# A change to a kernel

A Trainium2 kernel in raw Bass. Each change is traced through the code before it is run; then its result is given, and at the end why.

## The inputs

From the reference program:

~~~python
kernel_name = 'mk_cond_resid_d2_seqx_r2_a6ed5a'
_drawn_inputs = setup_inputs
def setup_inputs(seed: int=0):
    np.random.seed(seed)
    _w = jnp.asarray
    def _rec_inputs():
        import jax
        import jax.numpy as jnp
        _rk = jax.random.key(seed)
        x = -0.0003929 + 0.9999 * jax.random.normal(jax.random.fold_in(_rk, 1), (2, 2048, 512), jnp.float32)
        _lenS = 2048 - jax.random.randint(jax.random.fold_in(_rk, 7), (2,), 0, max(1, 2048 // 4) + 1, jnp.int32)
        _lenS2 = 2048 - jax.random.randint(jax.random.fold_in(_rk, 8), (2,), 0, max(1, 2048 // 4) + 1, jnp.int32)
        cond_1024 = jax.random.uniform(jax.random.fold_in(_rk, 11), (2, 512), jnp.float32, 0.0, 0.999994)
        _validS = jnp.arange(2048)[None, :] < _lenS[:, None]
        _validS2 = jnp.arange(2048)[None, :] < _lenS2[:, None]
        _causal = jnp.tril(jnp.ones((2048, 2048), dtype=bool))
        mask_SxS_bk0 = jnp.logical_not(jnp.broadcast_to(_validS[0:1, :], (2048, 2048)))
        return (x, cond_1024, mask_SxS_bk0)
    x, cond_1024, mask_SxS_bk0 = _rec_inputs()
    def _L0_cond_setup():
        import jax, jax.numpy as jnp
        import numpy as np
        DT = 0.001
        T_SUBSTEPS = 4
        key = jax.random.key(seed)
        k1, k2 = jax.random.split(key)
        inputs = jax.random.normal(k1, (32, 256, 512), dtype=jnp.float32)
        initial_state = jax.random.uniform(k2, (32, 512), dtype=jnp.float32)
        return {'inputs': inputs, 'initial_state': initial_state}
    _L0_cond_all = _L0_cond_setup()
    _L0_cond_in = {k: v for k, v in _L0_cond_all.items() if k in ()}
    del _L0_cond_all
    def _L1_cond_setup():
        import jax, jax.numpy as jnp
        import numpy as np
        B, T, D, H = (2, 1024, 512, 16)
        E = D // H
        key = jax.random.key(seed)
        ks = jax.random.split(key, 7)
        s = 1.0 / np.sqrt(D)
        return {'x': jax.random.normal(ks[0], (B, T, D), dtype=jnp.float32), 't': jax.random.normal(ks[1], (B, D), dtype=jnp.float32), 'mask': jnp.tril(jnp.ones((T, T), dtype=bool)), 'Wq': jax.random.normal(ks[2], (D, D), dtype=jnp.float32) * s, 'Wk': jax.random.normal(ks[3], (D, D), dtype=jnp.float32) * s, 'Wv': jax.random.normal(ks[4], (D, D), dtype=jnp.float32) * s, 'Wt': jax.random.normal(ks[5], (D, D), dtype=jnp.float32) * s, 'Wo': jax.random.normal(ks[6], (D, D), dtype=jnp.float32) * s}
    _L1_cond_all = _L1_cond_setup()
    _L1_cond_in = {k: v for k, v in _L1_cond_all.items() if k in ('Wq', 'Wk', 'Wv', 'Wt', 'Wo')}
    del _L1_cond_all
    return {'x': x, 'cond_1024': cond_1024, 'mask_SxS_bk0': mask_SxS_bk0, 'L1_cond_Wq': _L1_cond_in['Wq'], 'L1_cond_Wk': _L1_cond_in['Wk'], 'L1_cond_Wv': _L1_cond_in['Wv'], 'L1_cond_Wt': _L1_cond_in['Wt'], 'L1_cond_Wo': _L1_cond_in['Wo']}
def setup_inputs(seed=0):
    import zlib
    import numpy as np
    out = dict(_drawn_inputs(seed))
    spreads = {}
    factors = {}
    for name, (base, spread) in spreads.items():
        noise = np.random.default_rng([zlib.crc32(name.encode()), seed]).standard_normal(out[name].shape)
        drawn = base * np.exp(spread * noise) if base else spread * noise
        out[name] = jnp.asarray(drawn.astype(out[name].dtype))
    for name, factor in factors.items():
        out[name] = (out[name] * factor).astype(out[name].dtype)
    return out
~~~

## The kernel

This version passes the check below. Parts that the changes do not touch are left out, as marked.

~~~python
import concourse.bass as bass
from concourse import mybir
from contextlib import ExitStack
def spiking_residual_attention(nc, x, cond, mask, wq, wk, wv, wt, wo, out, FORCE=None):
    fp32 = mybir.dt.float32
    i32 = mybir.dt.int32
    u8 = mybir.dt.uint8
    ALU = mybir.AluOpType
    ACT = mybir.ActivationFunctionType
    AX = mybir.AxisListType.X
    B, SEQ, D = x.shape
    H = 16
    E = D // H
    P = 128
    G = D // P
    SUB = 4
    CHUNK = 512
    NC = SEQ // CHUNK
    TPC = CHUNK // P
    NT = SEQ // P
    HG = P // E
    SLAB = 32
    SLOTS = NC + 2
    DT = 0.001
    PER_SPIKE = 999.99993896484375
    SCALE = float(E) ** -0.5
    NEG = -3.4028234663852886e38
    ARENA = 12970
# ... lines 29 to 32 left out
    mask_words = mask.rearrange("(p r) s -> p (r s)", p=P).bitcast(i32)
    row0_words = mask[0:1, :].bitcast(i32)
    def w_rows(w):
        return w.rearrange("(j p) d -> p j d", p=P)
    ctx = ExitStack()
    with ctx:
        def sb(name, shape, dt=fp32):
            return ctx.enter_context(nc.sbuf_tensor(name, shape, dt))
        def pb(name):
            return ctx.enter_context(nc.psum_tensor(name, [P, 512], fp32))
        def sem(name):
            return ctx.enter_context(nc.semaphore(name))
        xn = sb("xn", [P, B * NT, D])
        xT = sb("xT", [P, SLOTS, G, CHUNK])
        wk_sb = sb("wk_sb", [P, G, D])
# ... lines 48 to 55 left out
        U = sb("U", [P, G, B, SLAB])
# ... lines 57 to 82 left out
        vpre = sb("vpre", [P, G])
        nvlt = sb("nvlt", [P, G])
        vstar = sb("vstar", [P, G])
        spk = sb("spk", [P, G])
# ... lines 87 to 93 left out
        def cut(n, fresh=False):
            if fresh:
                at[0] = 0
            at[0] += n
            assert at[0] <= ARENA
            return arena[:, at[0] - n:at[0]]
        rate2 = cut(G * 2 * CHUNK, True).rearrange("p (g n) -> p g n", g=G)
        PATH = 2 * CHUNK + 2
        path = cut(G * PATH).rearrange("p (g n) -> p g n", g=G)
        late = path[:, :, 0:2 * CHUNK]
        left = cut(CHUNK + 1)
        spikes = cut(G * CHUNK).rearrange("p (g n) -> p g n", g=G)
# ... lines 106 to 110 left out
        row0 = orow.bitcast(i32)
# ... lines 112 to 116 left out
        masks = xn[:, NT:2 * NT, :].rearrange("p t d -> p (t d)").bitcast(i32)
# ... lines 118 to 120 left out
        pAP = pb("pAP")
        pY = pb("pY")
        pS = pb("pS")
        pM = pb("pM")
# ... lines 125 to 127 left out
        ps_w = pM[:, 152:216].rearrange("p (k h) -> p k h", k=G)
        ps_rows = pM[:, 0:P]
        ps_cols = pM[:, P:2 * P].rearrange("p (j h) -> p j h", j=G)
        ps_comb = pM[:, 256:384].rearrange("p (k h) -> p k h", k=G)
        ps_mrow = pM[0:1, 384:512]
        ps_mcol = pAP[:, 384:385]
        ps_tot = pAP[:, 385:386]
        ps_bad = pAP[:, 386:387]
        def chunk_slot(b, c):
            return (b * NC + c) % SLOTS
        USE_WT, USE_WQ, USE_WV, USE_WO = 0, G, 2 * G, 3 * G + TPC
        def use_back(k):
            return 3 * G if k == 0 else 4 * G + k * TPC
        def hm_b():
            return headmask[:, 0:HG].unsqueeze(1).to_broadcast([P, G, HG])
        def hm_slab():
            return headmask[:, :].unsqueeze(1).to_broadcast([P, G, SLAB])
        def pe_transpose_tile(dst, src):
            for i, s in enumerate(src):
                last = nc.tensor.transpose(dst[:, i * P:(i + 1) * P], s, ident[:, :])
            return last
        def slab(i):
            return slice(i * SLAB, (i + 1) * SLAB)
        def pe_A(b, slot):
            for g in range(G):
                for t in range(TPC):
                    last = nc.tensor.matmul(pAP[slab(t), 0:P], U[:, g, b, :], xT[:, slot, g, t * P:(t + 1) * P],
                                            start=(g == 0), stop=(g == G - 1))
            return last
        def pe_Y(b, c, par):
            for t in range(TPC):
                last = nc.tensor.matmul(pY[slab(t), :], A_sb[:, par, t, :], xn[:, b * NT + c * TPC + t, :],
                                        start=(c == 0), stop=(c == NC - 1), skip_group_check=True)
            return last
        def pe_combine(by):
            for k in range(G):
                last = nc.tensor.matmul(ps_comb[:, k, :], rows[:, k * P:(k + 1) * P], by, start=True, stop=True)
            return last
        def pe_heads(wT):
            for k in range(G):
                for j in range(G):
                    last = nc.tensor.matmul(ps_rows[slab(j), :], vec[:, k, j, :], wT[:, k, j * P:(j + 1) * P],
                                            start=(k == 0), stop=(k == G - 1))
            return last
        def pe_w():
            for j in range(G):
                last = nc.tensor.matmul(pY[slab(j), :], qsel[:, j, :], wk_sb[:, j, :], start=True, stop=True)
            return last
        def pe_scores(b):
            for g in range(G):
                for c in range(NC):
                    last = nc.tensor.matmul(pS[slab(c), :], w_sb[:, g, :], xT[:, chunk_slot(b, c), g, :],
                                            start=(g == 0), stop=(g == G - 1))
            return last
        def pe_z(b):
            for t in range(TPC):
                for c in range(NC):
                    last = nc.tensor.matmul(pS[slab(c), :], pT[:, t, slab(c)], xn[:, b * NT + c * TPC + t, :],
                                            start=(t == 0), stop=(t == TPC - 1))
            return last
# ... lines 188 to 194 left out
        s_xin = [sem(f"s_xin{i}") for i in range(B * NC)]
        s_wt = sem("s_wt")
        s_wq = sem("s_wq")
        s_wk = sem("s_wk")
        s_wv = sem("s_wv")
        s_wo = sem("s_wo")
        s_mask = sem("s_mask")
        s_mrow = sem("s_mrow")
        s_out = sem("s_out")
        s_pin = sem("s_pin")
        s_rate = sem("s_rate")
        s_xT = sem("s_xT")
        s_tp = sem("s_tp")
# ... lines 208 to 210 left out
        s_x1T = sem("s_x1T")
# ... lines 212 to 238 left out
        s_tot = sem("s_tot")
# ... lines 240 to 254 left out
        s_cnt = sem("s_cnt")
        s_hot = sem("s_hot")
        s_rs = sem("s_rs")
        s_rst = sem("s_rst")
        s_late = sem("s_late")
        s_spk = sem("s_spk")
        s_yp = sem("s_yp")
        s_orow = sem("s_orow")
        s_add = sem("s_add")
        s_add2 = sem("s_add2")
        s_xor = sem("s_xor")
        s_xs = sem("s_xs")
        s_gd = sem("s_gd")
        s_vd = sem("s_vd")
        s_dve = sem("s_dve")
        s_badp = sem("s_badp")
        UNITS = B * NC * G
        with nc.Block() as block:
            @block.sync
            def _(sp):
                def load_x(b, c):
                    sp.dma_start(xn[:, b * NT + c * TPC:b * NT + (c + 1) * TPC, :],
                                 x_t[b, :, c * TPC:(c + 1) * TPC, :]).then_inc(s_xin[b * NC + c], 16)
                sp.dma_start(cond_rows, cond.rearrange("b (g p) -> (b g) p", p=P)).then_inc(s_cond, 16)
                load_x(0, 0)
                sp.dma_start(wstage, w_rows(wt)).then_inc(s_wt, 16)
                sp.dma_start(wq_sb, w_rows(wq)).then_inc(s_wq, 16)
                load_x(0, 1)
                sp.dma_start(row0, row0_words.to_broadcast([P, SEQ // 4])).then_inc(s_mrow, 16)
                for c in range(NC):
                    sp.dma_start(mask0[slab(c), :], mask[0:1, c * CHUNK:(c + 1) * CHUNK]
                                 .to_broadcast([SLAB, CHUNK])).then_inc(s_mrow, 16)
                sp.dma_start(wk_sb[:, :, :], w_rows(wk)).then_inc(s_wk, 16)
                sp.dma_start(masks, mask_words).then_inc(s_mask, 16)
                load_x(0, 2)
                load_x(0, 3)
                sp.wait_ge(s_bk, USE_WT + G)
                sp.dma_start(wstage, w_rows(wv)).then_inc(s_wv, 16)
                sp.wait_ge(s_bk, USE_WV + G)
                sp.dma_start(wstage, w_rows(wo)).then_inc(s_wo, 16)
                sp.wait_ge(s_xs, 1)
                for c in range(NC):
# ... lines 297 to 308 left out
            def _(pool):
                nc.gpsimd.memset(ident[:, :], 0.0).then_inc(s_const, 1)
                pool.wait_ge(s_const, 1)
                nc.gpsimd.affine_select(out=ident[:, :], in_=ident[:, :], compare_op=ALU.not_equal, fill=1.0,
                                        base=0, pattern=[[-1, P]], channel_multiplier=1).then_inc(s_const, 1)
                nc.gpsimd.memset(ones[:, :], 1.0).then_inc(s_const, 1)
                nc.gpsimd.iota(left_ii, pattern=[[-1, CHUNK + 1]], base=CHUNK, channel_multiplier=0).then_inc(s_iota, 1)
                pool.wait_ge(s_iota, 1)
                nc.gpsimd.tensor_copy(left, left_ii).then_inc(s_steps, 1)
                nc.gpsimd.memset(headmask[:, :], 0.0)
                nc.gpsimd.memset(U[:, :, :, :], 0.0)
                nc.gpsimd.memset(vec[:, :, :, :], 0.0)
                nc.gpsimd.memset(below1[:, :], -BELOW1)
                nc.gpsimd.memset(w_sb[:, :, :], 0.0).then_inc(s_const, 1)
                pool.wait_ge(s_const, 4)
                nc.gpsimd.memset(headmask[:, 0:HG], 1.0).then_inc(s_const, 1)
                pool.wait_ge(s_const, 5)
                nc.gpsimd.affine_select(out=headmask[:, 0:HG], in_=headmask[:, 0:HG], compare_op=ALU.is_ge, fill=0.0,
                                        base=0, pattern=[[-E, HG]], channel_multiplier=1).then_inc(s_const, 1)
                pool.wait_ge(s_const, 6)
                nc.gpsimd.affine_select(out=headmask[:, 0:HG], in_=headmask[:, 0:HG], compare_op=ALU.is_gt, fill=0.0,
                                        base=E, pattern=[[E, HG]], channel_multiplier=-1).then_inc(s_const, 1)
                def fill(b):
                    if b == 0:
                        pool.wait_ge(s_condT, 1)
                    else:
                        pool.wait_ge(s_pp, b)
                    nc.gpsimd.memset(prob, NEG).then_inc(s_neg, 1)
                def add_rows(b):
                    pool.wait_ge(s_orow, b + 1)
                    for t in range(NT):
                        if b == 0 or t % 2 == 0:
                            nc.gpsimd.tensor_tensor(xn[:, b * NT + t, :], xn[:, b * NT + t, :], orow,
                                                    ALU.add).then_inc(s_add, 1)
                def unit_rates(b, c):
                    for g in range(G):
                        u = (b * NC + c) * G + g
                        pool.wait_ge(s_hot, u + 1)
                        nc.gpsimd.tensor_tensor(spikes[:, g, :], spikes[:, g, :], rate2[:, g, 0:2 * CHUNK:2],
                                                ALU.mult).then_inc(s_rs, 1)
                def unit_spikes(b, c):
                    for g in range(G):
                        u = (b * NC + c) * G + g
                        pool.wait_ge(s_xT, u + 1)
                        pool.wait_ge(s_spk, u + 1)
                        xs = xT[:, chunk_slot(b, c), g, :]
                        nc.gpsimd.tensor_tensor(xs, xs, spikes[:, g, :], ALU.add).then_inc(s_x1T, 1)
                fill(0)
                for b in range(B):
                    for c in range(NC):
                        unit_rates(b, c)
                        unit_spikes(b, c)
                        if (b, c) == (1, 2):
                            fill(1)
                add_rows(0)
                add_rows(1)
            @block.scalar
            def _(act):
                def bank_evict(use, dst):
                    act.wait_ge(s_bk, use + 1)
                    nc.scalar.copy(dst, pbk[use % 2][:, :]).then_inc(s_bkout, 1)
                def weight_evict(dst, use):
                    for k in range(G):
                        bank_evict(use + k, dst[:, k, :])
                def unit_evict(b, c):
                    for g in range(G):
                        u = (b * NC + c) * G + g
                        act.wait_ge(s_pin, u + 1)
                        if u >= G:
                            act.wait_ge(s_late, u - G + 1)
                            act.wait_ge(s_rs, u - G + 1)
                        nc.scalar.activation(rate2[:, g, :].rearrange("p (n two) -> p n two", two=2),
                                             pin[u % 2][:, :].unsqueeze(2).to_broadcast([P, CHUNK, 2]),
                                             ACT.Relu, scale=DT).then_inc(s_rate, 1)
                        if g == 0 and b * NC + c == SLOTS:
                            act.wait_ge(s_sp, 1)
                        if g == 0 and b * NC + c == SLOTS - 3:
                            act.wait_ge(s_tp, 1)
                        nc.scalar.copy(xT[:, chunk_slot(b, c), g, :], pin[u % 2][:, :]).then_inc(s_xT, 1)
                act.wait_ge(s_const, 5)
                def unit_count(b, c):
                    for g in range(G):
                        u = (b * NC + c) * G + g
                        act.wait_ge(s_path, u + 1)
                        if u:
                            act.wait_ge(s_cnt, u)
                        nc.scalar.activation(above, path[:, g, 3:PATH:2], ACT.Relu, bias=below1[:, :]).then_inc(s_abv, 1)
                        act.wait_ge(s_abv, u + 1)
                        nc.scalar.activation(above, above, ACT.Sign,
                                             accum_out=cnt[:, (b * NC + c) % 2, g:g + 1]).then_inc(s_cnt, 1)
                def unit_rstar(b, c):
                    for g in range(G):
                        u = (b * NC + c) * G + g
                        act.wait_ge(s_rs, u + 1)
                        act.wait_ge(s_cnt, u - g + G)
                        if u:
                            act.wait_ge(s_rst, u)
                        nc.scalar.activation(above, spikes[:, g, :], ACT.Copy,
                                             accum_out=rstar[:, b * NC + c, g:g + 1]).then_inc(s_rst, 1)
                def back_evict(b, c):
                    for t in range(TPC):
                        bank_evict(use_back(b * NC + c) + t, xn[:, b * NT + c * TPC + t, :])
                def A_evict(b, c):
                    n = b * NC + c
                    act.wait_ge(s_Ar, n + 1)
                    nc.scalar.copy(A_rows[:, :], pAP[:, 0:P]).then_inc(s_Are, 1)
                    act.wait_ge(s_Ap, n + 1)
                    if n >= 2:
                        act.wait_ge(s_Yc, n - 1)
                    nc.scalar.copy(A_sb[:, n % 2, :, :], pAP[:, P:2 * P].rearrange("p (t h) -> p t h", t=TPC)
                                   ).then_inc(s_A, 1)
                def by_group(x):
                    return x.rearrange("p k (j h) -> p k j h", j=G)
                def mid_y(b):
                    act.wait_ge(s_Yc, NC * (b + 1))
                    nc.scalar.copy(rows[:, :], pY[:, :]).then_inc(s_Ye, 1)
                    act.wait_ge(s_yc, b + 1)
                    nc.scalar.copy(vec[:, :, :, 0:HG], by_group(ps_comb[:, :, 0:H])).then_inc(s_y, 1)
                    act.wait_ge(s_qp, b + 1)
                    nc.scalar.copy(he_rows[:, :], ps_rows).then_inc(s_qe, 1)
                def mid_w(b):
                    act.wait_ge(s_wp, b + 1)
                    nc.scalar.mul(rows[:, :], pY[:, :], SCALE).then_inc(s_wr, 1)
                    act.wait_ge(s_wtr, b + 1)
                    nc.scalar.copy(by_group(w_sb[:, :, 0:H]), pS[:, :].rearrange(
                        "p (k j h) -> p k j h", k=G, j=G)[:, :, :, 0:HG]).then_inc(s_w, 1)
                def mid_exp(b):
                    act.wait_ge(s_mx, b + 1)
                    nc.scalar.activation(prob, prob, ACT.Exp, bias=nmx[:, :],
                                         accum_out=psum_rows[:, :]).then_inc(s_ex, 1)
                    act.wait_ge(s_pp, b + 1)
                    nc.scalar.copy(pT[:, :, :], pY[:, :].rearrange("p (t n) -> p t n", t=TPC)).then_inc(s_pT, 1)
                def mid_part(b):
                    act.wait_ge(s_mb, b + 1)
                    nc.scalar.activation(part[:, :], ps_mcol, ACT.Exp, bias=mx[:, :], scale=-1.0).then_inc(s_f, 1)
                def mid_z(b):
                    act.wait_ge(s_zp, b + 1)
                    nc.scalar.copy(rows[:, :], pS[:, :]).then_inc(s_ze, 1)
                    act.wait_ge(s_zc, b + 1)
                    nc.scalar.copy(vec[:, :, :, 0:HG], by_group(ps_comb[:, :, 0:H])).then_inc(s_z, 1)
                    act.wait_ge(s_op, b + 1)
                    nc.scalar.copy(he_rows[:, :], ps_rows).then_inc(s_oe, 1)
                def mid_row(b):
                    act.wait_ge(s_yp, b + 1)
                    if b:
                        act.wait_ge(s_add, NT)
                    nc.scalar.copy(orow, pS[:, :]).then_inc(s_orow, 1)
                act.wait_ge(s_condT, 1)
                cols = pM[:, 0:B * G].rearrange("p (b g) -> p b g", b=B)
                nc.scalar.copy(vinit[:, :, :], cols).then_inc(s_vinit, 1)
                nc.scalar.copy(tcol[:, :, :], cols.rearrange("p b g -> p g b")).then_inc(s_tcol, 1)
                unit_evict(0, 0)
                weight_evict(wtT, USE_WT)
                unit_count(0, 0)
                unit_rstar(0, 0)
                weight_evict(wqT, USE_WQ)
                unit_evict(0, 1)
                unit_count(0, 1)
                unit_rstar(0, 1)
                unit_evict(0, 2)
                weight_evict(wvT, USE_WV)
                A_evict(0, 0)
                back_evict(0, 0)
                act.wait_ge(s_xor, 1)
                nc.scalar.activation(masks_f, masks, ACT.Square, accum_out=xorsum[:, :]).then_inc(s_xs, 1)
                unit_count(0, 2)
                unit_rstar(0, 2)
                unit_evict(0, 3)
                weight_evict(woT, USE_WO)
                A_evict(0, 1)
# ... lines 479 to 495 left out
                unit_count(1, 2)
                unit_rstar(1, 2)
                mid_part(0)
                unit_evict(1, 3)
                A_evict(1, 0)
                back_evict(1, 0)
                unit_count(1, 3)
                unit_rstar(1, 3)
                mid_z(0)
                A_evict(1, 1)
                back_evict(1, 1)
                A_evict(1, 2)
                back_evict(1, 2)
                mid_row(0)
                A_evict(1, 3)
                back_evict(1, 3)
                mid_y(1)
                mid_w(1)
                mid_exp(1)
                mid_part(1)
                mid_z(1)
                mid_row(1)
            @block.vector
            def _(dve):
                n = [0]
                def link(ins):
                    n[0] += 1
                    ins.then_inc(s_dve, 1)
                    dve.wait_ge(s_dve, n[0])
                def mark(ins):
                    n[0] += 1
                    ins.then_inc(s_dve, 1)
                def catch_up():
                    dve.wait_ge(s_dve, n[0])
                def chunk(b, c, mid):
                    k = b * NC + c
# ... lines 532 to 537 left out
                    for g in range(G):
                        dve.wait_ge(s_rate, u0 + g + 1)
                        nc.vector.tensor_tensor_scan(path[:, g, 2:PATH], rate2[:, g, :], rate2[:, g, :],
                                                     path[:, g, 1:2], ALU.add, ALU.add).then_inc(s_path, 1)
                    mid(0)
                    def mark_step(g):
                        dve.wait_ge(s_cnt, u0 + g + 1)
                        if k:
                            dve.wait_ge(s_x1T, u0 - G + g + 1)
                        nc.vector.tensor_scalar(spikes[:, g, :], left[:, 0:CHUNK], cn[:, g:g + 1], None,
                                                ALU.is_equal).then_inc(s_hot, 1)
                    def voltage_before(g):
                        mark(nc.vector.scalar_tensor_tensor(junk, left, cn[:, g:g + 1], path[:, g, 1:PATH:2],
                                                            ALU.is_equal, ALU.mult, accum_out=vprev[:, g:g + 1]))
                    mark_step(0)
                    mark_step(1)
                    dve.wait_ge(s_path, u0 + G)
                    voltage_before(0)
                    mark_step(2)
# ... lines 557 to 561 left out
                    for g in range(G):
                        nc.vector.scalar_tensor_tensor(
                            late[:, g, :].rearrange("p (n two) -> p n two", two=2),
                            path[:, g, 1:PATH - 2:2].unsqueeze(2).to_broadcast([P, CHUNK, 2]), 1.0,
                            rate2[:, g, :].rearrange("p (n two) -> p n two", two=2), ALU.is_ge,
                            ALU.mult).then_inc(s_late, 1)
                    mid(1)
                    rs = rstar[:, k, :]
                    dve.wait_ge(s_rst, u0 + G)
                    link(nc.vector.tensor_tensor(vpre[:, :], vprev[:, :], rs, ALU.add))
                    for _ in range(SUB - 1):
                        link(nc.vector.scalar_tensor_tensor(nvlt[:, :], vpre[:, :], 1.0, vpre[:, :], ALU.is_ge,
                                                            ALU.subtract))
                        link(nc.vector.tensor_tensor(vpre[:, :], rs, nvlt[:, :], ALU.subtract))
                    mark(nc.vector.scalar_tensor_tensor(nvlt[:, :], vpre[:, :], 1.0, vpre[:, :], ALU.is_ge,
                                                        ALU.subtract))
                    mark(nc.vector.tensor_scalar(spk[:, :], vpre[:, :], 1.0, PER_SPIKE, ALU.is_ge, ALU.mult))
                    catch_up()
                    link(nc.vector.tensor_scalar(vstar[:, :], nvlt[:, :], -1.0, None, ALU.mult))
                    dve.wait_ge(s_late, u0 + G)
                    for g in range(G):
                        mark(nc.vector.tensor_tensor_scan(late[:, g, :], late[:, g, :], late[:, g, :],
                                                          vstar[:, g:g + 1], ALU.add, ALU.add))
                    for g in range(G):
                        nc.vector.tensor_scalar(spikes[:, g, :], left[:, 0:CHUNK], cn[:, g:g + 1],
                                                spk[:, g:g + 1], ALU.is_equal, ALU.mult).then_inc(s_spk, 1)
                    catch_up()
                    link(nc.vector.tensor_copy(vend[:, k, :], late[:, :, 2 * CHUNK - 1]))
                    dve.wait_ge(s_spk, u0 + G)
                    mid(2)
                def time_vector():
                    dve.wait_ge(s_tp, 1)
                    dve.wait_ge(s_const, 7)
                    for b in range(B):
                        nc.vector.tensor_tensor(tpd[:, :, b, :],
                                                ps_tp[:, :, b].unsqueeze(2).to_broadcast([P, G, HG]), hm_b(),
                                                ALU.mult).then_inc(s_tpd, 1)
                    dve.wait_ge(s_Up, 1)
                    nc.vector.tensor_copy(U[:, :, :, 0:H], ps_U).then_inc(s_U, 1)
                def compare_masks():
                    dve.wait_ge(s_mask, 16)
                    dve.wait_ge(s_mrow, 16 * (1 + NC))
                    words = masks.rearrange("p (r w) -> p r w", r=NT)
                    nc.vector.tensor_tensor(words, words, row0.unsqueeze(1).to_broadcast([P, NT, SEQ // 4]),
                                            ALU.bitwise_xor).then_inc(s_xor, 1)
                def mid_q(b):
                    dve.wait_ge(s_qt, b + 1)
                    nc.vector.tensor_tensor(qsel[:, :, :], ps_cols, hm_slab(), ALU.mult).then_inc(s_q, 1)
                def mid_scores(b):
                    dve.wait_ge(s_neg, b + 1)
                    dve.wait_ge(s_sp, b + 1)
                    nc.vector.copy_predicated(prob, mask0, pS[:, :]).then_inc(s_sc, 1)
                    dve.wait_ge(s_sc, b + 1)
                    link(nc.vector.reduce_max(mx[:, :], prob, AX))
                    nc.vector.tensor_scalar(nmx[:, :], mx[:, :], -1.0, None, ALU.mult).then_inc(s_mx, 1)
                def mid_max(b):
                    dve.wait_ge(s_mt, b + 1)
                    link(nc.vector.reduce_max(mrow, ps_mrow.rearrange("o (c h) -> o h c", c=G), AX))
                    nc.vector.tensor_copy(mrow_all, mrow.unsqueeze(1).to_broadcast([1, G, SLAB])
                                          ).then_inc(s_mr, 1)
                def mid_share(b):
                    dve.wait_ge(s_f, b + 1)
                    nc.vector.tensor_tensor(share[:, :], part[:, :], psum_rows[:, :], ALU.mult).then_inc(s_sh, 1)
                def mid_comb(b):
                    dve.wait_ge(s_tot, b + 1)
                    link(nc.vector.reciprocal(rtot[:, :], ps_tot))
                    nc.vector.tensor_scalar(comb[:, :], same[:, :], part[:, :], rtot[:, :], ALU.mult,
                                            ALU.mult).then_inc(s_cb, 1)
                def mid_o(b):
                    dve.wait_ge(s_ot, b + 1)
                    link(nc.vector.tensor_tensor(osel[:, :, :], ps_cols, hm_slab(), ALU.mult))
                    nc.vector.reduce_sum(ocol[:, :], osel[:, :, :], AX).then_inc(s_o, 1)
                dve.wait_ge(s_const, 3)
                nc.vector.reduce_sum(same[:, :], ident[:, :].rearrange("p (i h) -> p h i", i=G), AX).then_inc(s_same, 1)
                dve.wait_ge(s_same, 1)
                nc.vector.tensor_copy(same_all[:, :, :], same[:, :].unsqueeze(1).to_broadcast([P, G, SLAB])
                                      ).then_inc(s_same, 1)
                dve.wait_ge(s_steps, 1)
                mids = {(0, 1, 0): lambda b: time_vector(), (0, 1, 1): lambda b: compare_masks(),
                        (1, 1, 0): mid_q, (1, 1, 2): mid_scores, (1, 2, 0): mid_max, (1, 2, 2): mid_share,
                        (1, 3, 0): mid_comb, (1, 3, 2): mid_o}
                for b in range(B):
                    for c in range(NC):
                        chunk(b, c, lambda point: mids.get((b, c, point), lambda b: None)(0))
                link(nc.vector.tensor_scalar(junk[:, 0:B * G], vinit[:, :, :].rearrange("p b g -> p (b g)"), 1.0,
                                             None, ALU.is_lt))
                link(nc.vector.tensor_reduce(good[:, 0:1], junk[:, 0:B * G], AX, ALU.min))
                link(nc.vector.tensor_scalar(junk[:, 0:UNITS], rstar[:, :, :].rearrange("p k g -> p (k g)"), 1.0,
                                             None, ALU.is_lt))
                link(nc.vector.tensor_reduce(good[:, 1:2], junk[:, 0:UNITS], AX, ALU.min))
# ... lines 652 to 656 left out
                nc.vector.scalar_tensor_tensor(goodall[:, :], xorsum[:, :], 0.0, goodall[:, :], ALU.is_equal,
                                               ALU.mult).then_inc(s_gd, 1)
                for mid in (mid_q, mid_scores, mid_max, mid_share, mid_comb, mid_o):
                    mid(1)
# ... lines 661 to 664 left out
                for t in range(1, NT, 2):
                    nc.vector.tensor_tensor(xn[:, NT + t, :], xn[:, NT + t, :], orow, ALU.add).then_inc(s_add2, 1)
            @block.tensor
            def _(pe):
                def bank_fill(use, src):
                    if use >= 2:
                        pe.wait_ge(s_bkout, use - 1)
                    return pe_transpose_tile(pbk[use % 2], src).then_inc(s_bk, 1)
                def weight(w, use):
                    for k in range(G):
                        bank_fill(use + k, [w[:, j, k * P:(k + 1) * P] for j in range(G)])
                def unit_in(b, c):
                    pe.wait_ge(s_xin[b * NC + c], 16)
                    for g in range(G):
                        u = (b * NC + c) * G + g
                        if u >= 2:
                            pe.wait_ge(s_xT, u - 1)
                        pe_transpose_tile(pin[u % 2], [xn[:, b * NT + c * TPC + t, g * P:(g + 1) * P]
                                                       for t in range(TPC)]).then_inc(s_pin, 1)
                def back(b, c):
                    k = b * NC + c
                    slot = chunk_slot(b, c)
                    pe.wait_ge(s_x1T, (k + 1) * G)
                    if k == 0:
                        pe.wait_ge(s_U, 1)
                    if k > 0:
                        pe.wait_ge(s_Are, k)
                    pe_A(b, slot).then_inc(s_Ar, 1)
                    bank_fill(use_back(k), [xT[:, slot, g, 0:P] for g in range(G)])
                    pe.wait_ge(s_Are, k + 1)
                    if k > 0:
                        pe.wait_ge(s_A, k)
                    nc.tensor.transpose(pAP[:, P:2 * P], A_rows[:, :], ident[:, :]).then_inc(s_Ap, 1)
                    for t in range(1, TPC):
                        bank_fill(use_back(k) + t, [xT[:, slot, g, t * P:(t + 1) * P] for g in range(G)])
                    pe.wait_ge(s_A, k + 1)
                    pe.wait_ge(s_bkout, use_back(k) + TPC)
                    if k == NC:
                        pe.wait_ge(s_pT, 1)
                    pe_Y(b, c, k % 2).then_inc(s_Yc, 1)
                def mid_y(b):
                    pe.wait_ge(s_Ye, b + 1)
                    pe.wait_ge(s_same, 2)
                    pe_combine(same[:, :]).then_inc(s_yc, 1)
                    pe.wait_ge(s_y, b + 1)
                    pe_heads(wqT).then_inc(s_qp, 1)
                    pe.wait_ge(s_qe, b + 1)
                    nc.tensor.transpose(pM[:, P:2 * P], he_rows[:, :], ident[:, :]).then_inc(s_qt, 1)
                def mid_w(b):
                    pe.wait_ge(s_q, b + 1)
                    pe.wait_ge(s_wk, 16)
                    pe_w().then_inc(s_wp, 1)
                    pe.wait_ge(s_wr, b + 1)
                    if b:
                        pe.wait_ge(s_orow, b)
                    pe_transpose_tile(pS, [rows[:, k * P:(k + 1) * P] for k in range(G)]).then_inc(s_wtr, 1)
                    pe.wait_ge(s_w, b + 1)
                    pe_scores(b).then_inc(s_sp, 1)
                def mid_exp(b):
                    pe.wait_ge(s_mx, b + 1)
                    nc.tensor.transpose(ps_mrow, mx[:, :], ident[:, :]).then_inc(s_mt, 1)
                    pe.wait_ge(s_ex, b + 1)
                    pe_transpose_tile(pY, [prob[:, t * P:(t + 1) * P] for t in range(TPC)]).then_inc(s_pp, 1)
                    pe.wait_ge(s_mr, b + 1)
                    nc.tensor.matmul(ps_mcol, mrow_all.rearrange("o c h -> o (c h)"), ident[0:1, 0:1],
                                     start=True, stop=True).then_inc(s_mb, 1)
                    pe.wait_ge(s_pT, b + 1)
                    pe_z(b).then_inc(s_zp, 1)
                def mid_tot(b):
                    pe.wait_ge(s_sh, b + 1)
                    nc.tensor.matmul(ps_tot, same_all[:, :, :].rearrange("p c h -> p (c h)"), share[:, :],
                                     start=True, stop=True).then_inc(s_tot, 1)
                def mid_z(b):
                    pe.wait_ge(s_cb, b + 1)
                    pe.wait_ge(s_ze, b + 1)
                    pe_combine(comb[:, :]).then_inc(s_zc, 1)
                    pe.wait_ge(s_z, b + 1)
                    pe_heads(wvT).then_inc(s_op, 1)
                    pe.wait_ge(s_oe, b + 1)
                    nc.tensor.transpose(pM[:, P:2 * P], he_rows[:, :], ident[:, :]).then_inc(s_ot, 1)
                def mid_row(b):
                    pe.wait_ge(s_o, b + 1)
                    for j in range(G):
                        last = nc.tensor.matmul(pS[:, :], ocol[:, j:j + 1].to_broadcast([P, P]), woT[:, j, :],
                                                start=(j == 0), stop=(j == G - 1))
                    last.then_inc(s_yp, 1)
# ... lines 751 to 785 left out
                mid_w(0)
                unit_in(1, 2)
                mid_exp(0)
                unit_in(1, 3)
                back(1, 0)
                mid_tot(0)
                mid_z(0)
                back(1, 1)
                back(1, 2)
                mid_row(0)
                back(1, 3)
                pe.wait_ge(s_gd, 1)
                nc.tensor.matmul(ps_bad, ones[:, :].to_broadcast([P, P]), goodall[:, :], start=True, stop=True).then_inc(s_badp, 1)
                mid_y(1)
                mid_w(1)
                mid_exp(1)
                mid_tot(1)
# ... lines 803 to 808 left out
        S = cut(SEQ)
        ST = cut(SEQ)
        O = cut(D)
        OT = cut(D).rearrange("p (j n) -> p j n", j=G)
# ... lines 813 to 860 left out
        def pe_A_general(b, c):
            for t in range(TPC):
                for g in range(G):
                    last = nc.tensor.matmul(pAP[:, t * H:(t + 1) * H], xT[:, c, g, t * P:(t + 1) * P],
                                            U[:, g, b, 0:H], start=(g == 0), stop=(g == G - 1))
            return last
        def pe_Y_general(b, c):
            for t in range(TPC):
                for k in range(G):
                    last = nc.tensor.matmul(pY[:, k * H:(k + 1) * H], xn[:, b * NT + c * TPC + t, k * P:(k + 1) * P],
                                            gA[:, t * H:(t + 1) * H], start=(c == 0 and t == 0 and k == 0),
                                            stop=(c == NC - 1 and t == TPC - 1), skip_group_check=True)
            return last
        with nc.Block() as block:
# ... lines 875 to 952 left out
            def _(dve):
                bad = dve.value_load(verdict[0:1, 0:1])
                with dve.If(bad > 0):
                    dve.sem_inc(g_res, 1)
                    dve.wait_ge(g_sel, 3)
                    OPS = 1 + SUB * 7 + 2
# ... lines 959 to 965 left out
                                def link(ins):
                                    ins.then_inc(g_dve, 1)
                                    done[0] += 1
                                    dve.wait_ge(g_dve, before + done[0])
# ... lines 970 to 1099 left out
_INS = ['x', 'cond_1024', 'mask_SxS_bk0', 'L1_cond_Wq', 'L1_cond_Wk', 'L1_cond_Wv', 'L1_cond_Wt', 'L1_cond_Wo']
_OUTS = [((2, 2048, 512), 'float32')]
def kernel(**inputs):
# ... lines 1103 to 1108 left out
    for name in _INS:
        a = _np.ascontiguousarray(inputs[name])
        arrays[f"in_{name}_dram"] = a
        args.append(nc.dram_tensor(f"in_{name}_dram", a.shape, _mybir.dt.from_np(a.dtype), kind="ExternalInput").ap())
    for i, (shape, dtype) in enumerate(_OUTS):
        dt = _mybir.dt.from_np(_np.dtype(dtype))
        args.append(nc.dram_tensor(f"out_{i}_dram", shape, dt, kind="ExternalOutput").ap())
# ... lines 1116 to 1120 left out
~~~

## The check

Each version is built for the chip and then run in the instruction-level simulator with its race detector on. The run must end, and the outputs must be finite and agree with the reference within bounds. A version can fail by a data race, a semaphore race, a deadlock, NaN or inf, wrong values, a read of memory that it has not written, or a refusal by the build. The simulator fills memory that was never written with NaN and refuses most reads of bytes that still belong to an earlier tile.

## Change 1, to the kernel above

~~~diff
--- before.py
+++ after.py
@@ -198,7 +198,8 @@
         s_wk = sem("s_wk")
         s_wv = sem("s_wv")
         s_wo = sem("s_wo")
-        s_mask = sem("s_mask")
+        s_mask = [sem(f"s_mask{q}") for q in range(NC)]
+        s_row0 = sem("s_row0")
         s_mrow = sem("s_mrow")
         s_out = sem("s_out")
         s_pin = sem("s_pin")
@@ -258,6 +259,8 @@
         s_rst = sem("s_rst")
         s_late = sem("s_late")
         s_spk = sem("s_spk")
+        s_sc1 = sem("s_sc1")
+        s_x1L = sem("s_x1L")
         s_yp = sem("s_yp")
         s_orow = sem("s_orow")
         s_add = sem("s_add")
@@ -277,17 +280,23 @@
                                  x_t[b, :, c * TPC:(c + 1) * TPC, :]).then_inc(s_xin[b * NC + c], 16)
                 sp.dma_start(cond_rows, cond.rearrange("b (g p) -> (b g) p", p=P)).then_inc(s_cond, 16)
                 load_x(0, 0)
+                sp.dma_start(row0, row0_words.to_broadcast([P, SEQ // 4])).then_inc(s_row0, 16)
+                def load_mask(q):
+                    n = NT * (SEQ // 4) // NC
+                    sp.dma_start(masks[:, q * n:(q + 1) * n], mask_words[:, q * n:(q + 1) * n]).then_inc(s_mask[q], 16)
+                load_mask(0)
                 sp.dma_start(wstage, w_rows(wt)).then_inc(s_wt, 16)
                 sp.dma_start(wq_sb, w_rows(wq)).then_inc(s_wq, 16)
                 load_x(0, 1)
-                sp.dma_start(row0, row0_words.to_broadcast([P, SEQ // 4])).then_inc(s_mrow, 16)
+                load_mask(1)
+                load_mask(2)
+                load_x(0, 2)
+                load_mask(3)
+                load_x(0, 3)
+                sp.dma_start(wk_sb[:, :, :], w_rows(wk)).then_inc(s_wk, 16)
                 for c in range(NC):
                     sp.dma_start(mask0[slab(c), :], mask[0:1, c * CHUNK:(c + 1) * CHUNK]
                                  .to_broadcast([SLAB, CHUNK])).then_inc(s_mrow, 16)
-                sp.dma_start(wk_sb[:, :, :], w_rows(wk)).then_inc(s_wk, 16)
-                sp.dma_start(masks, mask_words).then_inc(s_mask, 16)
-                load_x(0, 2)
-                load_x(0, 3)
                 sp.wait_ge(s_bk, USE_WT + G)
                 sp.dma_start(wstage, w_rows(wv)).then_inc(s_wv, 16)
                 sp.wait_ge(s_bk, USE_WV + G)
@@ -346,18 +355,24 @@
                         pool.wait_ge(s_hot, u + 1)
                         nc.gpsimd.tensor_tensor(spikes[:, g, :], spikes[:, g, :], rate2[:, g, 0:2 * CHUNK:2],
                                                 ALU.mult).then_inc(s_rs, 1)
-                def unit_spikes(b, c):
-                    for g in range(G):
-                        u = (b * NC + c) * G + g
+                def unit_spikes(b, c, units):
+                    k = b * NC + c
+                    pool.wait_ge(s_spk, k + 1)
+                    for g in range(units):
+                        pool.wait_ge(s_rst, k * G + g + 1)
+                        nc.gpsimd.tensor_scalar(spikes[:, g, :], spikes[:, g, :], 0.0, spk[:, g:g + 1],
+                                                ALU.is_gt, ALU.mult).then_inc(s_sc1, 1)
+                    for g in range(units):
+                        u = k * G + g
                         pool.wait_ge(s_xT, u + 1)
-                        pool.wait_ge(s_spk, u + 1)
+                        pool.wait_ge(s_sc1, u + 1)
                         xs = xT[:, chunk_slot(b, c), g, :]
                         nc.gpsimd.tensor_tensor(xs, xs, spikes[:, g, :], ALU.add).then_inc(s_x1T, 1)
                 fill(0)
                 for b in range(B):
                     for c in range(NC):
                         unit_rates(b, c)
-                        unit_spikes(b, c)
+                        unit_spikes(b, c, G // 2 if (b, c) == (B - 1, NC - 1) else G)
                         if (b, c) == (1, 2):
                             fill(1)
                 add_rows(0)
@@ -458,8 +473,8 @@
                 nc.scalar.copy(vinit[:, :, :], cols).then_inc(s_vinit, 1)
                 nc.scalar.copy(tcol[:, :, :], cols.rearrange("p b g -> p g b")).then_inc(s_tcol, 1)
                 unit_evict(0, 0)
+                unit_count(0, 0)
                 weight_evict(wtT, USE_WT)
-                unit_count(0, 0)
                 unit_rstar(0, 0)
                 weight_evict(wqT, USE_WQ)
                 unit_evict(0, 1)
@@ -469,7 +484,7 @@
                 weight_evict(wvT, USE_WV)
                 A_evict(0, 0)
                 back_evict(0, 0)
-                act.wait_ge(s_xor, 1)
+                act.wait_ge(s_xor, NC)
                 nc.scalar.activation(masks_f, masks, ACT.Square, accum_out=xorsum[:, :]).then_inc(s_xs, 1)
                 unit_count(0, 2)
                 unit_rstar(0, 2)
@@ -499,16 +514,16 @@
                 unit_evict(1, 3)
                 A_evict(1, 0)
                 back_evict(1, 0)
+                A_evict(1, 1)
+                back_evict(1, 1)
                 unit_count(1, 3)
                 unit_rstar(1, 3)
-                mid_z(0)
-                A_evict(1, 1)
-                back_evict(1, 1)
                 A_evict(1, 2)
                 back_evict(1, 2)
-                mid_row(0)
+                mid_z(0)
                 A_evict(1, 3)
                 back_evict(1, 3)
+                mid_row(0)
                 mid_y(1)
                 mid_w(1)
                 mid_exp(1)
@@ -575,20 +590,33 @@
                         link(nc.vector.tensor_tensor(vpre[:, :], rs, nvlt[:, :], ALU.subtract))
                     mark(nc.vector.scalar_tensor_tensor(nvlt[:, :], vpre[:, :], 1.0, vpre[:, :], ALU.is_ge,
                                                         ALU.subtract))
-                    mark(nc.vector.tensor_scalar(spk[:, :], vpre[:, :], 1.0, PER_SPIKE, ALU.is_ge, ALU.mult))
+                    if k:
+                        dve.wait_ge(s_sc1, u0)
+                    n[0] += 1
+                    nc.vector.tensor_scalar(spk[:, :], vpre[:, :], 1.0, PER_SPIKE, ALU.is_ge,
+                                            ALU.mult).then_inc(s_dve, 1)
                     catch_up()
-                    link(nc.vector.tensor_scalar(vstar[:, :], nvlt[:, :], -1.0, None, ALU.mult))
+                    nc.vector.tensor_scalar(vstar[:, :], nvlt[:, :], -1.0, None, ALU.mult).then_inc(s_spk, 1)
+                    dve.wait_ge(s_spk, k + 1)
                     dve.wait_ge(s_late, u0 + G)
                     for g in range(G):
                         mark(nc.vector.tensor_tensor_scan(late[:, g, :], late[:, g, :], late[:, g, :],
                                                           vstar[:, g:g + 1], ALU.add, ALU.add))
-                    for g in range(G):
-                        nc.vector.tensor_scalar(spikes[:, g, :], left[:, 0:CHUNK], cn[:, g:g + 1],
-                                                spk[:, g:g + 1], ALU.is_equal, ALU.mult).then_inc(s_spk, 1)
                     catch_up()
                     link(nc.vector.tensor_copy(vend[:, k, :], late[:, :, 2 * CHUNK - 1]))
-                    dve.wait_ge(s_spk, u0 + G)
                     mid(2)
+                def last_spikes(b, c):
+                    for g in range(G // 2, G):
+                        u = (b * NC + c) * G + g
+                        dve.wait_ge(s_rst, u + 1)
+                        mark(nc.vector.tensor_scalar(spikes[:, g, :], spikes[:, g, :], 0.0, spk[:, g:g + 1],
+                                                     ALU.is_gt, ALU.mult))
+                    for g in range(G // 2, G):
+                        u = (b * NC + c) * G + g
+                        dve.wait_ge(s_xT, u + 1)
+                        catch_up()
+                        xs = xT[:, chunk_slot(b, c), g, :]
+                        nc.vector.tensor_tensor(xs, xs, spikes[:, g, :], ALU.add).then_inc(s_x1L, 1)
                 def time_vector():
                     dve.wait_ge(s_tp, 1)
                     dve.wait_ge(s_const, 7)
@@ -596,19 +624,22 @@
                         nc.vector.tensor_tensor(tpd[:, :, b, :],
                                                 ps_tp[:, :, b].unsqueeze(2).to_broadcast([P, G, HG]), hm_b(),
                                                 ALU.mult).then_inc(s_tpd, 1)
+                def time_products():
                     dve.wait_ge(s_Up, 1)
                     nc.vector.tensor_copy(U[:, :, :, 0:H], ps_U).then_inc(s_U, 1)
-                def compare_masks():
-                    dve.wait_ge(s_mask, 16)
-                    dve.wait_ge(s_mrow, 16 * (1 + NC))
-                    words = masks.rearrange("p (r w) -> p r w", r=NT)
-                    nc.vector.tensor_tensor(words, words, row0.unsqueeze(1).to_broadcast([P, NT, SEQ // 4]),
+                def compare_masks(q):
+                    dve.wait_ge(s_mask[q], 16)
+                    if q == 0:
+                        dve.wait_ge(s_row0, 16)
+                    words = masks.rearrange("p (r w) -> p r w", r=NT)[:, q * TPC:(q + 1) * TPC, :]
+                    nc.vector.tensor_tensor(words, words, row0.unsqueeze(1).to_broadcast([P, TPC, SEQ // 4]),
                                             ALU.bitwise_xor).then_inc(s_xor, 1)
                 def mid_q(b):
                     dve.wait_ge(s_qt, b + 1)
                     nc.vector.tensor_tensor(qsel[:, :, :], ps_cols, hm_slab(), ALU.mult).then_inc(s_q, 1)
                 def mid_scores(b):
                     dve.wait_ge(s_neg, b + 1)
+                    dve.wait_ge(s_mrow, 16 * NC)
                     dve.wait_ge(s_sp, b + 1)
                     nc.vector.copy_predicated(prob, mask0, pS[:, :]).then_inc(s_sc, 1)
                     dve.wait_ge(s_sc, b + 1)
@@ -637,12 +668,20 @@
                 nc.vector.tensor_copy(same_all[:, :, :], same[:, :].unsqueeze(1).to_broadcast([P, G, SLAB])
                                       ).then_inc(s_same, 1)
                 dve.wait_ge(s_steps, 1)
-                mids = {(0, 1, 0): lambda b: time_vector(), (0, 1, 1): lambda b: compare_masks(),
-                        (1, 1, 0): mid_q, (1, 1, 2): mid_scores, (1, 2, 0): mid_max, (1, 2, 2): mid_share,
-                        (1, 3, 0): mid_comb, (1, 3, 2): mid_o}
+                mids = {(0, 0, 0): [lambda: compare_masks(0)], (0, 0, 1): [lambda: compare_masks(1)],
+                        (0, 1, 0): [time_vector, lambda: compare_masks(2)],
+                        (0, 1, 1): [time_products, lambda: compare_masks(3)],
+                        (1, 1, 0): [lambda: mid_q(0)], (1, 1, 2): [lambda: mid_scores(0)],
+                        (1, 2, 0): [lambda: mid_max(0)], (1, 2, 1): [lambda: mid_share(0)],
+                        (1, 3, 0): [lambda: mid_comb(0)]}
                 for b in range(B):
                     for c in range(NC):
-                        chunk(b, c, lambda point: mids.get((b, c, point), lambda b: None)(0))
+                        def mid(point):
+                            for part_of in mids.get((b, c, point), []):
+                                part_of()
+                        chunk(b, c, mid)
+                last_spikes(B - 1, NC - 1)
+                mid_o(0)
                 link(nc.vector.tensor_scalar(junk[:, 0:B * G], vinit[:, :, :].rearrange("p b g -> p (b g)"), 1.0,
                                              None, ALU.is_lt))
                 link(nc.vector.tensor_reduce(good[:, 0:1], junk[:, 0:B * G], AX, ALU.min))
@@ -684,7 +723,11 @@
                 def back(b, c):
                     k = b * NC + c
                     slot = chunk_slot(b, c)
-                    pe.wait_ge(s_x1T, (k + 1) * G)
+                    if k == B * NC - 1:
+                        pe.wait_ge(s_x1T, k * G + G // 2)
+                        pe.wait_ge(s_x1L, G // 2)
+                    else:
+                        pe.wait_ge(s_x1T, (k + 1) * G)
                     if k == 0:
                         pe.wait_ge(s_U, 1)
                     if k > 0:
@@ -789,11 +832,11 @@
                 unit_in(1, 3)
                 back(1, 0)
                 mid_tot(0)
-                mid_z(0)
                 back(1, 1)
                 back(1, 2)
+                mid_z(0)
+                back(1, 3)
                 mid_row(0)
-                back(1, 3)
                 pe.wait_ge(s_gd, 1)
                 nc.tensor.matmul(ps_bad, ones[:, :].to_broadcast([P, P]), goodall[:, :], start=True, stop=True).then_inc(s_badp, 1)
                 mid_y(1)
~~~

### Trace

1. The hunks, with G = TPC = NC = 4, NT = 16, k = b·4 + c.
- Semaphores: `s_mask` becomes four; `s_row0`, `s_sc1`, `s_x1L` are new.
- Sync: `row0` gets `s_row0`; `masks` loads in four quarters; `wk_sb` and `mask0` move later.
- Pool `unit_spikes`: it builds `spikes` itself from `spk`, for 2 units only at k = 7.
- Scalar: `unit_count(0,0)` earlier, `s_xor` wait 4, tail reordered.
- Vector `chunk`: `s_spk` rises once a chunk; the loop writing `spikes` and its wait go; `last_spikes` is new.
- Vector: `time_products` split off, `compare_masks(q)`, `s_mrow` wait moved, `mids` rearranged, `mid_o(0)` after the loop.
- Tensor: `back` waits differently at k = 7; `mid_z(0)` and `mid_row(0)` move later.

2. Mask loads. A quarter is n = 16·512/4 = 2048 words, which equals TPC rows of 512 words, so `words[:, q*4:(q+1)*4, :]` is exactly what `s_mask[q]` covers. `s_row0` is waited at q = 0, and later quarters follow on the same queue. `s_mrow` now has four DMAs, total 64 = `16 * NC`, the full count; the Trainium skill, "DMA: Bandwidth & Descriptors", says only the full count means that all data landed. `s_xor` reaches 4 and the scalar wait is `NC`. Consistent.

3. Pool values. After `unit_rates`, `spikes` is the one-hot times the rate; `is_gt 0` times `spk` equals the old one-hot times `spk` wherever that rate is positive. With a zero rate `vpre` stays at `vprev`; the printed lines give no sign of a spike there. No certain value fault.

4. Pool ordering. Is `spk` complete at `s_spk ≥ k+1`? The vector engine runs `catch_up()` after the `spk` write and only then the `vstar` instruction that raises `s_spk`. Is the overwrite of `spk` in the next chunk guarded? `dve.wait_ge(s_sc1, u0)` with u0 = 4k covers all four reads of chunk k−1; k = 7 needs 28, and `s_sc1` ends at 30. The scalar read of `spikes` is covered by `s_rst`, the add by `s_sc1 ≥ u+1` (29, 30 at k = 7). `mark_step` needs `s_x1T` up to 28 of 30. All reachable.

5. The removed `dve.wait_ge(s_spk, u0 + G)` ordered reads of `cn` by the removed loop. The remaining readers are `mark_step` (followed through `s_rs`, `s_rst` to the wait on `s_rst`) and marked instructions caught by `catch_up()`. Lines 532 to 537 and 557 to 561 of `chunk` are left out and are not guessed at.

6. `last_spikes`: g = 2, 3 wait `s_rst` 31, 32 and `s_xT` 31, 32, with `catch_up()` before the adds. `s_x1L` reaches 2; `back(1,3)` waits `s_x1T ≥ 30` and `s_x1L ≥ 2`. Pool touches g = 0, 1 only, so the bytes are disjoint.

7. Does the new tail close a cycle? Tensor order: `unit_in(1,3)`, `back(1,0)`, `mid_tot(0)`, `back(1,1)`, `back(1,2)`, `mid_z(0)`, `back(1,3)`, `mid_row(0)`. `mid_share(0)` now sits at (1,2,1), before `dve.wait_ge(s_rst, u0+G)`, and needs `s_f` from `mid_part(0)`, which follows `unit_rstar(1,2)`. That needs `s_rs` 28, which needs `s_hot` 28 from `mark_step`, issued before `mid(1)`. No cycle. `unit_count(1,3)` now follows `back_evict(1,1)`, which needs `mid_tot(0)` (share, done) and `s_x1T` 24. `mid_comb(0)` at (1,3,0) needs only `s_tot`. `back(1,3)` needs `s_Are ≥ 7` and `s_x1L`, both earlier. `mid_o(0)` needs `s_ot` from `mid_z(0)`, which needs scalar `mid_z(0)`, placed after `back_evict(1,2)`. The printed tail completes.

8. Bank pAP holds the A scores (columns 0:256), `ps_mcol` (384), `ps_tot` (385). The Trainium skill, "PSUM — Partial Sum Buffer", states that two engines on one bank and quadrant collide even at disjoint columns, so every pair must be ordered. The vector read is `nc.vector.reciprocal(rtot[:, :], ps_tot)` in `mid_comb(0)`, over all 128 partitions; its completion is announced by `s_cb` (through `link`).

9. How did the passing code order it? Tensor ran `mid_tot(0)`, then `mid_z(0)` with `pe.wait_ge(s_cb, 1)`, then `back(1,1)`. Thus every pAP write of k = 5 came after the reciprocal, and the scalar reads in `A_evict(1,1)` followed those writes.

10. After the change `back(1,1)` (k = 5) directly follows `mid_tot(0)`. Its waits before `pe_A` are `s_x1T ≥ 24` and `s_Are ≥ 5`. `s_x1T` 24 comes from pool chunk (1,1), which depends on vector chunk (1,1), long before point (1,3,0). `s_Are` 5 comes from `A_evict(1,0)`, which depends on `s_Ar` 5, raised before `mid_tot(0)`. Neither passes through the reciprocal. In the other direction the reciprocal waits for `s_tot ≥ 1` only, raised before `pe_A`, plus `s_rate` 32 from `unit_evict(1,3)`, which precedes `A_evict(1,0)`. So the matmuls into `pAP[slab(t), 0:P]`, the transpose into `pAP[:, P:2*P]` and the scalar copies of `A_evict(1,1)` are unordered with the vector read of column 385 of the same bank, all four quadrants.

11. Does k = 6 add an order? `back(1,2)` waits `s_x1T ≥ 28` from chunk (1,2), again before the reciprocal, and `s_Are ≥ 6`. The first `s_cb` wait is now in `mid_z(0)`, after both. The pair stays open over two whole `back` calls, and the timing makes overlap natural: `s_tot` releases the vector read at the moment the tensor engine moves on to `pe_A`.

12. Other banks. `mid_part(0)` reads `ps_mcol` before `unit_evict(1,3)` and `A_evict(1,0)`, unchanged. pM: `mid_z(0)` on tensor follows `s_cb`, hence `mid_max(0)`; `mid_o(0)` reads `ps_cols` before `s_o`, and the next pM write follows `mid_row(0)`. pS: `mid_row(0)` follows `s_ze`. `ps_bad` follows `back(1,3)`, which waits `s_A ≥ 8`. `row0` aliases `orow`; its last read precedes `s_xor` 4, waited on the scalar queue before `mid_row(0)`. These close.

13. The early moves (`unit_count(0,0)` before `weight_evict(wtT)`, `time_products` at (0,1,1)) interact with tensor lines 751 to 785, which are left out. On printed lines `unit_count(0,0)` needs only `s_path` 4, which follows `unit_evict(0,0)`, and `compare_masks(0)` needs DMAs issued before any sync wait.

14. Weighing. No deadlock, miscount or unwritten read shows in the printed lines. One unordered pair exists on every schedule: the vector read of `ps_tot` against tensor writes and scalar reads of bank pAP in `back(1,1)` and `back(1,2)`, because `pe.wait_ge(s_cb, 1)` moved behind them. The columns are disjoint, so the outcome depends on the bank being judged as a whole, as the skill's rule has it. The forecast is a data race by PSUM bank conflict.

Verdict before the run: it fails with a data race (chance of passing: 22 in 100).

### Result

The version failed with a data race.

~~~text
PsumBankConflict: PSUM bank conflict (core 0): DVE READ(pAP) and the earlier PE WRITE(pAP) both use PSUM bank 4, partitions 0-31, and nothing orders them: the earlier instruction is PE instruction #491 and engine DVE is only synchronized with PE instructions through #478.
Prior Instruction I-2237 :  PE Matmult out=[dt.float32@pAP_set:[[512, 32], [1, 128]]] in=[dt.float32@xT_set+11776:[[12288, 128], [1, 128]], dt.float32@U_set+224:[[256, 128], [1, 32]]] start_tensor_calc=False stop_tensor_calc=True tile_size=(128, 32) tile_position=(0, 0) 
Current Instruction I-1497 : DVE Reciprocal wait:S[s_tot]>=1 out=[dt.float32@rtot_set:[[1, 128], [1, 1]]] in=[dt.float32@pAP_set+385:[[512, 128], [1, 1]]]  update:S[s_dve]++1
~~~

## Trying a fix

Step 10 found this fault: I-2237, `xT_set+11776` (slot 5, g = 3) and `U_set+224` (b = 1), is `pe_A` in `back(1, 1)`; I-1497 reads `pAP_set+385`. Moving `mid_z(0)` removed the order. The tensor queue needs `s_cb` ≥ 1 before `back(1, 1)`, covering `back(1, 2)` too.

~~~diff
--- before.py
+++ after.py
@@ -833,4 +833,5 @@
                 back(1, 0)
                 mid_tot(0)
+                pe.wait_ge(s_cb, 1)
                 back(1, 1)
                 back(1, 2)
~~~

The wait puts every bank write of `back(1, 1)` after the reciprocal, and `A_evict(1, 1)` follows through `s_Ar`. `mid_comb(0)` needs `s_tot` and `s_rate` 32, both reachable without `back(1, 1)`: `unit_evict(1, 3)` precedes `A_evict(1, 0)`, and point (1,3,0) comes before any wait on the counts of chunk (1,3). So no cycle shows. A second fault in the reordered tail could still surface, through left-out lines, but the printed orders close. Chance of passing: 88 in 100.

The patched version passed the check.

The pass shows that ordering `back(1, 1)` behind the reciprocal is enough for the check; the patched version was not run on a chip. The patch cures the fault and keeps the new tail, giving up the overlap of `pe_A` with `mid_comb(0)`. The forecast's claim that point (1,3,0) precedes any wait on the counts rested partly on left-out lines 532 to 537. No hunk was tested alone.

## Why change 1 failed

The rule is in the Trainium skill, "PSUM — Partial Sum Buffer": two engines must not use one bank and quadrant at once, even at disjoint columns. Before the change, `pe.wait_ge(s_cb, b + 1)` in tensor `mid_z(0)` stood ahead of `back(1, 1)`.

A chip would be harmed when the accesses overlap in time: the skill gives status 1004 and mostly wrong data for the colliding reader (not run).

The trace in hindsight. Step 11 is false in saying that the pair stays open over two whole `back` calls, and step 14 repeats the excess: the scalar queue now runs `unit_rstar(1, 3)` before `A_evict(1, 2)`, and its wait `s_rs` ≥ 29 passes through `s_hot` from `mark_step(0)` of chunk (1, 3), which follows the linked reciprocal. So `A_evict(1, 2)` and the pAP transpose behind `s_Are` ≥ 7 are ordered, and in `back(1, 2)` only `pe_A` is open.

Steps 9 and 10 decided it: they located the displaced `s_cb` wait and named the pair that the message reports. The message settles step 14's doubt: it reports bank 4, partitions 0-31, although the columns are disjoint. The further pairs of steps 10 and 11 (the transpose of `back(1, 1)`, `A_evict(1, 1)`, `pe_A` of `back(1, 2)`) are not reported; they involve the same read, and the patched version orders them behind it by the same wait.

Step 6's sentence that Pool touches g = 0, 1 only holds for `unit_spikes`; `unit_rates(1, 3)` on Pool also writes `spikes` of g = 2, 3, ordered ahead of `last_spikes` through `s_rs` and `s_rst`.

Steps 5 and 13 rested on left-out lines, step 7 on the unprinted `mark_step(3)`, and step 3 on a guess about zero rates. The patched version keeps all those lines and passes, which settles them for the simulator and the inputs run only.

To carry over. When a change moves a phase later on one engine's queue, list the waits that move with it, and check every PSUM bank that another engine reads or writes against the accesses that now come first, by bank and quadrant rather than by column.
